# A change to a kernel

A Trainium2 kernel in raw Bass. Each change is traced through the code before it is run; then its result is given, and at the end why.

## The inputs

From the reference program:

~~~python
kernel_name = 'mk_decoder_postln_d2_seqx_r4_8726a9'
~~~

The reference program's inputs, by name, type and shape:

~~~text
x: float32 [4, 512, 256]
ctx_768: float32 [4, 64, 192]
mask_BxS2_bk0: bool [4, 64]
mask_BxS_bf1: bool [4, 512]
mask_BxS2_bf1: bool [4, 64]
L0_attn_W_qkv: float32 [256, 768]
L0_attn_b_qkv: float32 [768]
L0_attn_W_out: float32 [256, 256]
L0_attn_b_out: float32 [256]
L0_xattn_ln_x_g: float32 [192]
L0_xattn_ln_x_b: float32 [192]
L0_xattn_ln_l_g: float32 [256]
L0_xattn_ln_l_b: float32 [256]
L0_xattn_qn_g: float32 [64]
L0_xattn_kn_g: float32 [64]
L0_xattn_Wq: float32 [256, 256]
L0_xattn_Wkv: float32 [512, 192]
L0_xattn_Wlkv: float32 [512, 256]
L0_xattn_Wo: float32 [256, 256]
L0_xattn_bo: float32 [256]
L0_ffn_Wr: float32 [256, 8]
L0_ffn_W1: float32 [8, 256, 1024]
L0_ffn_W2: float32 [8, 1024, 256]
L1_attn_Wq: float32 [256, 1024]
L1_attn_Wk: float32 [256, 1024]
L1_attn_Wv: float32 [256, 1024]
L1_attn_pre_proj: float32 [16, 16]
L1_attn_post_proj: float32 [16, 16]
L1_attn_mem_k: float32 [16, 16, 64]
L1_attn_mem_v: float32 [16, 16, 64]
L1_attn_Wo: float32 [1024, 256]
L1_attn_bo: float32 [256]
L1_xattn_Wq: float32 [256, 128]
L1_xattn_Wk: float32 [192, 128]
L1_xattn_Wv: float32 [192, 256]
L1_xattn_W_film_in: float32 [256, 512]
L1_xattn_b_film_in: float32 [512]
L1_xattn_W_film_out: float32 [256, 512]
L1_xattn_b_film_out: float32 [512]
L1_xattn_g_norm_in: float32 [256]
L1_xattn_b_norm_in: float32 [256]
L1_xattn_g_norm_out: float32 [256]
L1_xattn_b_norm_out: float32 [256]
L1_xattn_g_ffn: float32 [256]
L1_xattn_b_ffn: float32 [256]
L1_xattn_W1: float32 [256, 1024]
L1_xattn_b1: float32 [1024]
L1_xattn_W2: float32 [1024, 256]
L1_xattn_b2: float32 [256]
L1_xattn_log_dt: float32 [256]
L1_xattn_A_re: float32 [256, 64]
L1_xattn_A_im: float32 [256, 64]
L1_xattn_C_re: float32 [256, 64]
L1_xattn_C_im: float32 [256, 64]
L1_xattn_D_skip: float32 [256]
L1_xattn_mod_gate: float32 []
L1_ffn_router_w: float32 [256, 64]
L1_ffn_router_b: float32 [64]
L1_ffn_w1: float32 [64, 256, 64]
L1_ffn_b1: float32 [64, 64]
L1_ffn_w2: float32 [64, 64, 256]
L1_ffn_b2: float32 [64, 256]
L1_ffn_sw1: float32 [2, 256, 512]
L1_ffn_sb1: float32 [2, 512]
L1_ffn_sw2: float32 [2, 512, 256]
L1_ffn_sb2: float32 [2, 256]
~~~

## The kernel

This version passes the check below. Parts that the changes do not touch are left out, as marked.

~~~python
from contextlib import ExitStack
import numpy as np
import concourse.bass as bass
from concourse import mybir
F32 = mybir.dt.float32
I32 = mybir.dt.int32
U8 = mybir.dt.uint8
ACT = mybir.ActivationFunctionType
ALU = mybir.AluOpType
AX = mybir.AxisListType
P = 128
B, S, D = 4, 512, 256
# ... lines 13 to 177 left out
        py = [ps(f"py{i}", [P, D]) for i in range(2)]
# ... lines 179 to 568 left out
        pC, py = misc[0:C, 0:2 * P].rearrange("p (a q) -> p a q", a=2), misc[:, D:2 * D]
# ... lines 570 to 909 left out
        before = sb("before", [P, P])
# ... lines 911 to 1073 left out
        py = [ps(f"py{i}", [P, D]) for i in range(2)]
# ... lines 1075 to 1169 left out
                        act.activation(h[j % 2][:, half * 512:half * 512 + 512], ph[half][:], ACT.Relu).then_inc(h_done, 1)
                def result(j):
                    act.wait_ge(y_full, j + 1)
                    if j >= 3:
                        act.wait_ge(y_stored[j % 3], 16 * (j // 3))
                    act.copy(ys[:, j % 3, :], py[j % 2][:]).then_inc(y_done, 1)
                rows(0)
                rows(1)
                relu(0)
                for j in range(SLOTS):
                    if j + 1 < SLOTS:
                        relu(j + 1)
                    result(j)
                    if j + 2 < SLOTS:
                        rows(j + 2)
                    c, k = j // K.PIECES, j % K.PIECES
                    if c < CHUNKS and k == 1:
                        K.growth(act, c)
                    if c < CHUNKS and k == 2:
                        K.waves(act, c)
            @block.vector
            def _(dve):
                for j in range(SLOTS):
                    if j >= 2:
                        dve.wait_ge(y_full, j - 1)
                    for half in range(2):
                        dve.wait_ge(h_turned, 2 * j + half + 1)
                        dve.tensor_copy(hT[j % 2][:, half * HF:half * HF + HF, :], pT[half][:]).then_inc(hT_ready, 1)
                    if j // K.PIECES < CHUNKS:
                        K.piece(dve, j // K.PIECES, j % K.PIECES)
H1, DH1 = 16, 64
INNER1 = H1 * DH1
MEM = 16
TOP1 = 64
R8 = P // H1
NR = P // R8
HIDE = -1e30
GONE = -3e38
ORDER = (0, 3, 1, 2)
KEYS1 = MEM + S
KK1 = INNER1 // P
CH1 = KEYS1 // P + 1
STEPS1 = NR // 2
GROUPS1 = B * NT
PAIRS1 = GROUPS1 * STEPS1
def l1_group(n):
    return n // NT, ORDER[n % NT]
def l1_tile(g):
    n, r = g // NR, g % NR
    i = ORDER[n % NT]
    return n, i, r, MEM + i * P + R8 * (r + 1)
def l1_units(k):
    b, pos, s = k // (NT * STEPS1), k // STEPS1 % NT, k % STEPS1
    if k == -1:
        return [("q", 0, m) for m in range(KK1)] + [("k", 0, m) for m in range(KK1)] + [("s", 0, j) for j in range(8)]
    if k < 0 or k >= PAIRS1:
        return []
    if pos == 0:
        return [("s", 1, 2 * s + a) for a in range(2)] if b == 0 and s < 4 else []
    if pos == 1:
        if s < 2:
            return [("v", b, 5 * s + m) for m in range(5)]
        j = (s - 2) % 3
        return [("s", NT * b + 2 + (s - 2) // 3, x) for x in ((0, 1, 2), (3, 4, 5), (6, 7))[j]]
    if b + 1 == B:
        return []
    if pos == 2:
        return ([("q", b + 1, 2 * s + a) for a in range(2)] if s < 4 else
                [("k", b + 1, 2 * (s - 6) + a) for a in range(2)] if s >= 6 else [])
    if s < 2:
        return [("k", b + 1, 2 * (s + 2) + a) for a in range(2)]
    if s < 4:
        return [("s", NT * (b + 1), 4 * (s - 2) + a) for a in range(4)]
    return [("s", NT * (b + 1) + 1, 2 * (s - 4) + a) for a in range(2)]
def l1_fills(unit):
    kind, n, j = unit
    return 1 if kind != "s" else 4 if l1_group(n)[1] == NT - 1 else 2
def l1_heads(k):
    n = k // STEPS1 - 1
    s = k % STEPS1
# ... lines 1250 to 1259 stand in the diff
        return [n]
    if n >= 1 and s == 0 and (n - 1) % NT != 0 and n - 1 < GROUPS1 - 1:
        return [n - 1]
    return []
def l1_attention(nc, G):
    with ExitStack() as ctx:
        sb, ps, sem = buffers(nc, ctx, "a1")
        wo = sb("wo", [P, KK1, D])
        w = sb("w", [P, KD, INNER1])
        xv = sb("xv", [P, KD, P])
        ones = sb("ones", [1, P])
        bo = sb("bo", [1, D])
        mv = sb("mv", [MEM, INNER1])
        cut = sb("cut", [P, R8])
        kpre = sb("kpre", [P, P])
        kpost = sb("kpost", [P, P])
        kp = sb("kp", [P, 4, P])
        kT = sb("kT", [P, KK1, KEYS1])
        qT = G.branch[:].rearrange("p t d -> p (t d)").rearrange("p (m s) -> p m s", m=KK1)
        v = sb("v", [P, CH1, INNER1])
        aT_small = sb("aT_small", [P, 2, H1, P])
        aT_large = sb("aT_large", [P, NT, H1, P])
        edge = sb("edge", [P, 2, H1, 2 * R8])
        stage = sb("stage", [P, 2, 2 * KEYS1])
        rows = sb("rows", [P, 4, KEYS1])
        mixed = sb("mixed", [P, 4, KEYS1])
        rest = sb("rest", [P, 2, KEYS1])
        least = sb("least", [P, 2])
        probs = sb("probs", [P, 4, CH1 * P])
        best = sb("best", [P, 2, TOP1 // 8, 8])
        negmax = sb("negmax", [P, 4])
        den = sb("den", [P, 4])
        rden = sb("rden", [P, 4])
        cT = sb("cT", [P, KK1, P])
        wk0 = aT_large[:].rearrange("p c h q -> p (c h q)")[:, 0:KD * INNER1].rearrange("p (k n) -> p k n", k=KD)
        psc = [ps(f"psc{i}", [P, 512]) for i in range(2)]
        pmix = ps("pmix", [P, 2, 512])
        pat = ps("pat", [P, 8, P])
        pO = [ps(f"pO{i}", [P, 512]) for i in range(2)]
        loaded, mk_loaded, w_loaded, wk_loaded = sem("loaded"), sem("mk_loaded"), sem("w_loaded"), sem("wk_loaded")
        kron, padded, v_padded = sem("kron"), sem("padded"), sem("v_padded")
        sc_full, sc_read, stage_out = sem("sc_full"), sem("sc_read"), [sem(f"stage_out{i}") for i in range(2)]
        rows_in = [sem(f"rows_in{i}") for i in range(4)]
        mix_full, mixed_ready, cut_done, top_ready = sem("mix_full"), sem("mixed_ready"), sem("cut_done"), sem("top_ready")
        neg_ready, sums_ready, kp_ready = sem("neg_ready"), sem("sums_ready"), sem("kp_ready")
        zeroed, post_full, aT_ready, o_full, o_read = (
            sem("zeroed"), sem("post_full"), sem("aT_ready"), sem("o_full"), sem("o_read"))
        dve_steps, found, compared, masked, inverted = (
            sem("dve_steps"), sem("found"), sem("compared"), sem("masked"), sem("inverted"))
        d = G.dram
        scale = DH1 ** -0.5
        BANK = 512
        HALF = KEYS1 // 2
        NG = 2 * PAIRS1
        LAST = TOP1 // 8 - 1
        def cuts(n):
            return [(0, n, 0)] if n <= BANK else [(0, HALF, 0), (HALF, n, 1)]
        def mix_banks(g):
            return {0, 1} if l1_tile(g)[3] > BANK else {g % 2}
        def chunks(g):
            return -(-l1_tile(g)[3] // P)
        def post_banks(g):
            return {0, 1} if chunks(g) > 4 else {g % 2}
        def before(g, banks):
            return max((x + 1 for x in range(max(g - 3, 0), g) if banks(x) & banks(g)), default=0)
        def searched(g):
            return l1_tile(g)[3] > TOP1
        def turned_over(g):
            return TOP1 < l1_tile(g)[3] <= TOP1 + 6 * R8
        def searches(g):
            return sum(searched(x) for x in range(g))
        def group_of_aT(n):
            return aT_small if ORDER[n % NT] < 2 else aT_large
        first_fill, first_unit = {}, {}
        fills, units = 0, 0
        for k in range(-1, PAIRS1):
            for u in l1_units(k):
                first_fill[u] = fills
                fills += l1_fills(u)
                if u[0] == "s":
# ... lines 1340 to 1345 left out
        with nc.Block() as block:
            @block.sync
            def _(sp):
                def weights(name, to, signal):
                    sp.dma_start(to, d[f"L1_attn_{name}"].rearrange("(k p) n -> p k n", p=P)).then_inc(signal, 16)
# ... lines 1351 to 1368 left out
                weights("Wq", w[:], w_loaded)
                weights("Wk", wk0, wk_loaded)
# ... lines 1371 to 1386 left out
                weights("Wv", w[:], w_loaded)
                for k in range(-3, PAIRS1):
# ... lines 1389 to 1394 left out
                    b, pos, s = k // (NT * STEPS1), k // STEPS1 % NT, k % STEPS1
                    if k >= 0 and b + 1 < B:
                        if (pos, s) == (1, 3):
                            sp.wait_ge(sc_full, fills_to(("v", b, 9)))
                            weights("Wq", w[:], w_loaded)
                        if (pos, s) == (2, 4):
                            sp.wait_ge(sc_full, fills_to(("q", b + 1, KK1 - 1)))
                            weights("Wk", w[:], w_loaded)
                        if (pos, s) == (3, 2):
                            sp.wait_ge(sc_full, fills_to(("k", b + 1, KK1 - 1)))
                            weights("Wv", w[:], w_loaded)
            LOADS = 16 * (1 + 2 * R8 + 3)
            @block.tensor
            def _(pe):
# ... lines 1409 to 1435 left out
                    for k in range(KD):
                        at = b * S + c * P - MEM
                        x = xv[:, k, :] if c == 0 else G.xT[:, k, at:at + rows_]
                        ins = pe.matmul(out[0:rows_, :], x, w[:, k, half], start=(k == 0), stop=(c > 0 and k == KD - 1))
                    if c == 0:
                        ins = pe.matmul(out[:], G.ident[0:MEM, :], mv[:, half], start=False, stop=True)
                    full(ins)
                def scores(n, j):
                    b, i = l1_group(n)
                    wd = MEM + (i + 1) * P
                    for a in range(2):
                        r = slice(64 * a, 64 * a + 64)
                        for lo, hi in ((0, wd),) if wd <= BANK else ((0, HALF), (HALF, wd)):
                            out = bank()
                            full(pe.matmul(out[:, 0:hi - lo], qT[r, j, i * P:(i + 1) * P], kT[r, j, lo:hi],
                                           start=True, stop=True))
                def mix(g):
                    wd = l1_tile(g)[3]
                    pe.wait_ge(rows_in[g % 4], 16 * (g // 4 + 1))
                    if before(g, mix_banks):
                        pe.wait_ge(mixed_ready, before(g, mix_banks))
                    for lo, hi, piece in cuts(wd):
                        at = piece if wd > BANK else g % 2
                        ins = pe.matmul(pmix[:, at, 0:hi - lo], kpre[:], rows[:, g % 4, lo:hi], start=True, stop=True)
                    ins.then_inc(mix_full, 1)
                def post(g):
                    pe.wait_ge(kp_ready, g + 1)
                    if before(g, post_banks):
                        pe.wait_ge(aT_ready, before(g, post_banks))
                    at = 0 if chunks(g) > 4 else 4 * (g % 2)
                    for c in range(chunks(g)):
                        ins = pe.matmul(pat[:, at + c, :], probs[:, g % 4, c * P:(c + 1) * P], kp[:, g % 4, :],
                                        start=True, stop=True)
                    ins.then_inc(post_full, 1)
                def heads(n, j):
                    b, i = l1_group(n)
                    if j % 4 == 0:
                        pe.wait_ge(aT_ready, NR * (n + 1))
                        pe.wait_ge(sc_read, fills_to(("v", b, 9)))
                        if n_out[0] >= 2:
                            pe.wait_ge(o_read, n_out[0] - 1)
                    out, aT = pO[n_out[0] % 2], group_of_aT(n)
                    at = (j % 4) * P
                    for c in range(i + 1):
                        for a in range(2):
                            h = 2 * j + a
                            pe.matmul(out[64 * a:64 * a + 64, at:at + P], v[:, c, h * DH1:(h + 1) * DH1], aT[:, c, h, :],
                                      start=(c == 0), stop=False)
                    for a in range(2):
                        h = 2 * j + a
                        ins = pe.matmul(out[64 * a:64 * a + 64, at + P - 2 * R8:at + P], v[:, i + 1, h * DH1:(h + 1) * DH1],
                                        edge[:, n % 2, h, :], start=False, stop=True)
                    if j % 4 == 3:
                        ins.then_inc(o_full, 1)
                        n_out[0] += 1
                def output(n):
                    b, i = l1_group(n)
                    pe.wait_ge(o_read, n_out[0])
                    out = pO[n_out[0] % 2]
                    for m in range(KK1):
                        pe.matmul(out[:, 0:D], cT[:, m, :], wo[:, m, :], start=(m == 0), stop=False)
                    pe.matmul(out[:, 0:D], ones[:], bo[:], start=False, stop=False)
                    pe.matmul(out[:, 0:D], G.ident[:], G.x[:, b * NT + i, :], start=False, stop=True).then_inc(o_full, 1)
                    n_out[0] += 1
                def side(k):
                    for kind, x, j in l1_units(k):
                        if kind == "s":
                            scores(x, j)
                        elif kind == "v":
                            values(x, j)
                        else:
                            project(kind, x, j)
                def products(k):
                    for n in l1_outs(k):
                        output(n)
                    for n, j in l1_heads(k):
                        heads(n, j)
                pe.wait_ge(mk_loaded, 32)
                side(-1)
                pe.wait_ge(loaded, LOADS)
# ... lines 1516 to 1522 stand in the diff
                        if k + 2 < PAIRS1:
                            mix(2 * (k + 2) + a)
# ... lines 1525 to 1532 stand in the diff
            @block.scalar
            def _(act):
                n_fill, n_out = [0], [0]
                def empty(to, columns):
                    act.wait_ge(sc_full, n_fill[0] + 1)
                    act.copy(to, psc[n_fill[0] % 2][columns]).then_inc(sc_read, 1)
                    n_fill[0] += 1
                def scores(u):
                    _, n, j = u
                    b, i = l1_group(n)
                    wd = MEM + (i + 1) * P
                    x = first_unit[u]
                    if x >= 2:
                        act.wait_ge(stage_out[x % 2], 16 * (x // 2))
                    for a in range(2):
                        for lo, hi in ((0, wd),) if wd <= BANK else ((0, HALF), (HALF, wd)):
                            empty(stage[:, x % 2, a * wd + lo:a * wd + hi], (slice(0, P), slice(0, hi - lo)))
                def values(b, m):
                    c, half = m // 2, slice(m % 2 * 512, m % 2 * 512 + 512)
                    n = NT * b - 1
                    if m == 0 and n >= 0:
                        act.wait_ge(o_full, 3 * n + 2)
                    if m == 0 and n < 0:
                        act.wait_ge(padded, 4)
                    rows_ = P if c < NT else MEM
                    empty(v[0:rows_, c, half], (slice(0, rows_), slice(0, 512)))
                def mixed_out(g):
                    wd = l1_tile(g)[3]
                    act.wait_ge(mix_full, g + 1)
                    if g >= 4 and searched(g - 4):
                        act.wait_ge(masked, searches(g - 3))
                    elif g >= 4:
                        act.wait_ge(sums_ready, g - 3)
                    for lo, hi, piece in cuts(wd):
                        at = piece if wd > BANK else g % 2
                        ins = act.activation(mixed[:, g % 4, lo:hi], pmix[:, at, 0:hi - lo], ACT.Copy,
                                             scale=-1.0 if turned_over(g) else 1.0)
                    ins.then_inc(mixed_ready, 1)
                def negated(g):
                    act.wait_ge(top_ready, g + 1)
                    top, sign = (least[:, g % 2:g % 2 + 1], 1.0) if turned_over(g) else (best[:, g % 2, 0, 0:1], -1.0)
                    act.activation(negmax[:, g % 4:g % 4 + 1], top, ACT.Identity, scale=sign * scale).then_inc(neg_ready, 1)
                def exps(g):
                    n, i, r, wd = l1_tile(g)
                    x = mixed[:, g % 4, 0:wd]
                    if searched(g):
                        act.wait_ge(masked, searches(g + 1))
                        x = probs[:, g % 4, 0:wd]
                    if g >= 4:
                        act.wait_ge(post_full, g - 3)
                    act.wait_ge(zeroed, 4 * n + min(r + 1, 4))
                    act.wait_ge(neg_ready, g + 1)
                    act.activation(probs[:, g % 4, 0:wd], x, ACT.Exp, bias=negmax[:, g % 4:g % 4 + 1],
                                   scale=-scale if turned_over(g) else scale,
                                   accum_out=den[:, g % 4:g % 4 + 1]).then_inc(sums_ready, 1)
                def post_out(g):
                    n, i, r, wd = l1_tile(g)
                    act.wait_ge(post_full, g + 1)
                    if r == 0 and n >= 2:
                        act.wait_ge(o_full, 3 * (n - 2) + 2)
                    at = 0 if chunks(g) > 4 else 4 * (g % 2)
                    q = slice(R8 * r, R8 * r + R8)
                    ins = act.copy(group_of_aT(n)[:, 0:i + 1, :, q],
                                   pat[:, at:at + i + 1, :].rearrange("p c (q h) -> p c h q", h=H1))
                    if chunks(g) > i + 1:
                        e = R8 * (r - NR + 2)
                        ins = act.copy(edge[:, n % 2, :, e:e + R8],
                                       pat[:, at + i + 1, :].rearrange("p (q h) -> p h q", h=H1))
                    ins.then_inc(aT_ready, 1)
                def heads(j):
                    if j % 4 == 3:
                        act.wait_ge(o_full, n_out[0] + 1)
                        act.copy(cT[:, j - 3:j + 1, :].rearrange("p m q -> p (m q)"), pO[n_out[0] % 2][:]
                                 ).then_inc(o_read, 1)
                        n_out[0] += 1
                def output(n):
                    b, i = l1_group(n)
                    act.wait_ge(o_full, n_out[0] + 1)
                    act.copy(G.x[:, b * NT + i, :], pO[n_out[0] % 2][:, 0:D]).then_inc(o_read, 1)
                    n_out[0] += 1
                def side(k):
                    for u in l1_units(k):
                        kind, x, j = u
                        if kind == "s":
                            scores(u)
                        elif kind == "v":
                            values(x, j)
                        else:
                            to = qT[:, j, :] if kind == "q" else kT[:, j, MEM:]
                            empty(to, (slice(0, P), slice(0, 512)))
                def products(k):
                    for n in l1_outs(k):
                        output(n)
# ... lines 1626 to 1634 stand in the diff
                            mixed_out(2 * (k + 1) + a)
                        if 0 <= k < PAIRS1:
                            negated(2 * k + a)
# ... lines 1638 to 1645 stand in the diff
            @block.gpsimd
            def _(pool):
                pool.memset(kpre[:], 0.0).then_inc(padded, 1)
                pool.memset(kpost[:], 0.0).then_inc(padded, 1)
                pool.memset(xv[:], 0.0).then_inc(padded, 1)
                pool.memset(v[:, NT, :], 0.0).then_inc(padded, 1)
                pool.memset(ones[:], 1.0).then_inc(kron, 1)
                pool.wait_ge(padded, 4)
                pool.wait_ge(loaded, LOADS)
                def weights(k):
                    for a in range(2):
                        g = 2 * k + a
                        pool.wait_ge(inverted, k + 1)
                        if g >= 4:
                            pool.wait_ge(post_full, g - 3)
                        pool.tensor_scalar(kp[:, g % 4, :], kpost[:], rden[:, g % 4:g % 4 + 1], None, ALU.mult
                                           ).then_inc(kp_ready, 1)
                for k in range(-1, PAIRS1):
                    n, s = k // STEPS1, k % STEPS1
                    if k >= 0 and n % NT == 0 and s == 2:
                        b = n // NT
                        if b >= 1:
                            pool.wait_ge(sc_full, fills_to(("v", b - 1, 1)))
                        pool.tensor_copy(xv[:, :, MEM:P], G.xT[:, :, b * S:b * S + P - MEM]).then_inc(v_padded, 1)
                    for a in range(2):
                        g = 2 * (k + 1) + a
                        if g < NG:
                            pool.wait_ge(mixed_ready, g + 1)
                            wd = l1_tile(g)[3]
                            x = mixed[:, g % 4, wd - R8:wd]
                            pool.tensor_tensor(x, x, cut[:], ALU.subtract if turned_over(g) else ALU.add
                                               ).then_inc(cut_done, 1)
                        g = 2 * k + a
                        if k >= 0 and s < 2:
                            if g >= 4:
# ... lines 1681 to 1688 stand in the diff
                            wd = l1_tile(g)[3]
                            p, x = probs[:, g % 4, 0:wd], mixed[:, g % 4, 0:wd]
                            if g >= 4:
                                pool.wait_ge(post_full, g - 3)
                            pool.wait_ge(zeroed, 4 * n + min(2 * s + a + 1, 4))
                            pool.wait_ge(found, searches(g + 1))
                            if turned_over(g):
                                ins = pool.tensor_scalar(p, x, best[:, a, LAST, 0:1], -HIDE, ALU.is_gt, ALU.mult)
                            else:
                                ins = pool.tensor_scalar(p, x, best[:, a, LAST, 7:8], HIDE, ALU.is_lt, ALU.mult)
                            ins.then_inc(compared, 1)
                    for a in range(2):
                        g = 2 * k + a
                        if k >= 0 and searched(g):
                            wd = l1_tile(g)[3]
# ... lines 1704 to 1709 stand in the diff
                count = [0]
                def signal(ins):
                    count[0] += 1
                    ins.then_inc(dve_steps, 1)
                    return count[0]
                def after(step):
                    dve.wait_ge(dve_steps, step)
                def invert(k):
                    x = slice(2 * k % 4, 2 * k % 4 + 2)
                    dve.wait_ge(sums_ready, 2 * k + 2)
                    if k >= 2:
                        dve.wait_ge(kp_ready, 2 * (k - 1))
                    dve.reciprocal(rden[:, x], den[:, x]).then_inc(inverted, 1)
                for pair in range(PAIRS1):
                    lanes = [(a, 2 * pair + a, l1_tile(2 * pair + a)[3]) for a in range(2)]
                    last = [0, 0]
                    rows_of = [mixed[:, g % 4, 0:wd] for _, g, wd in lanes]
                    over = turned_over(2 * pair)
                    rounds = [(wd - TOP1) // R8 if over else LAST for _, _, wd in lanes]
                    for a, g, wd in lanes:
                        dve.wait_ge(cut_done, g + 1)
                        if g >= 2:
                            dve.wait_ge(neg_ready, g - 1)
                        if over:
                            dve.tensor_reduce(least[:, a:a + 1], rows_of[a], AX.X, ALU.min).then_inc(top_ready, 1)
                            last[a] = signal(dve.max(best[:, a, 0, :], rows_of[a]))
# ... lines 1736 to 1743 stand in the diff
                            if q > rounds[a]:
                                continue
                            if q == 1 and not over:
                                dve.wait_ge(top_ready, g + 1)
                            else:
                                after(last[a])
                            last[a] = signal(dve.match_replace(
                                rest[:, a, 0:wd], best[:, a, q - 1, :], rows_of[a] if q == 1 else rest[:, a, 0:wd],
                                GONE))
                        for a, g, wd in lanes:
                            if q > rounds[a]:
                                continue
                            after(last[a])
                            if q < rounds[a]:
                                last[a] = signal(dve.max(best[:, a, q, :], rest[:, a, 0:wd]))
                            else:
# ... lines 1760 to 1767 stand in the diff
FR = 512
FT = FR // P
def s4d_spectrum(nc, G, kf):
    with ExitStack() as ctx:
        sb, ps, sem = buffers(nc, ctx, "ss")
        kl = sb("kl", [P, NT, D])
        dft = sb("dft", [P, NT, 2 * FR])
        pf = [ps(f"pf{i}", [P, 512]) for i in range(2)]
        loaded, spectrum, stored = sem("loaded"), sem("spectrum"), sem("stored")
        with nc.Block() as block:
            @block.sync
            def _(sp):
                sp.dma_start(kl[:], G.s4d_positions.rearrange("p (j d) -> p j d", j=NT)).then_inc(loaded, 16)
                sp.dma_start(dft[:], G.dram["c_dft"].rearrange("(k p) f -> p k f", p=P)).then_inc(loaded, 16)
            @block.scalar
            def _(act):
                for n in range(2 * FT):
                    act.wait_ge(spectrum, n + 1)
                    act.copy(kf[:, n, :], pf[n % 2][:, 0:D]).then_inc(stored, 1)
            @block.tensor
            def _(pe):
                pe.wait_ge(loaded, 32)
                for m in range(2 * FT):
                    if m >= 2:
                        pe.wait_ge(stored, m - 1)
                    for k in range(NT):
                        ins = pe.matmul(pf[m % 2][:, 0:D], dft[:, k, m * P:(m + 1) * P], kl[:, k, :],
                                        start=(k == 0), stop=(k == NT - 1))
                    ins.then_inc(spectrum, 1)
def modulation_attention(nc, G, cT):
    with ExitStack() as ctx:
        sb, ps, sem = buffers(nc, ctx, "ma")
        wq = sb("wq", [P, KD, HV * DV])
        wk = sb("wk", [PC, 2, HV * DV])
        wv = sb("wv", [PC, 2, D])
        vmask = sb("vmask", [1, B * C], U8)
        tmask = sb("tmask", [P, TT], U8)
        keep = sb("keep", [P, TT])
        hide = sb("hide", [1, B, HV, C])
        ones = sb("ones", [1, P])
        qT = sb("qT", [P, B * S])
        kd = sb("kd", [P, B, HV, C])
        v = sb("v", [C, B, D])
        sc = sb("sc", [P, 2, HV, C])
        rest = sb("rest", [P, 2, HV, C])
        best = sb("best", [P, TOPV // 8, HV, 8])
        e = sb("e", [P, 2, HV, C])
        den = sb("den", [P, HV])
        mean = sb("mean", [P, 2, C])
        mT = sb("mT", [C, B * S])
        pp = [ps(f"pp{i}", [P, 512]) for i in range(2)]
        psc = [ps(f"psc{i}", [P, 512]) for i in range(2)]
        pt = [ps(f"pt{i}", [P, 512]) for i in range(2)]
        loaded, hidden, cleared = sem("loaded"), sem("hidden"), sem("cleared")
        full, emptied, kfull, kready = sem("full"), sem("emptied"), sem("kfull"), sem("kready")
        scored, shifted, exped, meaned, turned, stored = (
            sem("scored"), sem("shifted"), sem("exped"), sem("meaned"), sem("turned"), sem("stored"))
        dve_steps, mixed, cstored = sem("dve_steps"), sem("mixed"), sem("cstored")
        d = G.dram
        scale = DV ** -0.5
        with nc.Block() as block:
            @block.sync
            def _(sp):
                sp.dma_start(wq[:], d["L1_xattn_Wq"].rearrange("(k p) n -> p k n", p=P)).then_inc(loaded, 16)
                sp.dma_start(wk[:], d["L1_xattn_Wk"].rearrange("(k p) n -> p k n", p=PC)).then_inc(loaded, 16)
                sp.dma_start(wv[:], d["L1_xattn_Wv"].rearrange("(k p) n -> p k n", p=PC)).then_inc(loaded, 16)
                sp.dma_start(vmask[:], d["mask_BxS2_bf1"].rearrange("(a b) c -> a (b c)", a=1)).then_inc(loaded, 16)
                with nc.allow_non_contiguous_dma(reason="2048 bytes of a mask onto partitions"):
                    for b in range(B):
                        sp.dma_start(tmask[:, b * NT:(b + 1) * NT],
                                     d["mask_BxS_bf1"][b].rearrange("(t p) -> p t", p=P)).then_inc(loaded, 16)
            @block.tensor
            def _(pe):
                pe.wait_ge(loaded, 128)
                for n in range(B):
                    if n >= 2:
                        pe.wait_ge(emptied, n - 1)
                    for k in range(KD):
                        ins = pe.matmul(pp[n % 2][:], wq[:, k, :], G.xT[:, k, n * S:(n + 1) * S],
                                        start=(k == 0), stop=(k == KD - 1))
# ... lines 1848 to 2029 left out
def convolve(nc, G, cT, kf):
    with ExitStack() as ctx:
# ... lines 2032 to 2046 left out
        py = [ps(f"py{i}", [P, 512]) for i in range(2)]
# ... lines 2048 to 2053 left out
        def pair(p, j):
            return G.branch[:, :, :].rearrange("p (b j) d -> p b j d", b=B)[:, 2 * p:2 * p + 2, j, :]
        with nc.Block() as block:
# ... lines 2057 to 2065 left out
            def _(pe):
                pe.wait_ge(loaded, 96)
                pe.wait_ge(one, 1)
                for p in range(2):
                    for m in range(FT):
# ... lines 2071 to 2073 left out
                        for c in range(2):
                            for k in range(NT):
                                f = (c * FT + m) * P
                                ins = pe.matmul(pf[n % 2][:, c, :], dft[:, k, f:f + P], pair(p, k),
# ... lines 2078 to 2094 left out
            def _(pool):
                pool.wait_ge(loaded, 96)
                for p in range(2):
# ... lines 2098 to 2105 left out
                    for j in range(NT):
# ... lines 2107 to 2109 left out
                        pool.tensor_tensor(sk[:, n % 2], pair(p, j), skip[:].unsqueeze(1).to_broadcast([P, 2, D]),
# ... lines 2111 to 2160 left out
        py = [ps(f"py{i}", [P, 512]) for i in range(4)]
# ... lines 2162 to 2280 left out
        py = [ps(f"py{i}", [P, 512]) for i in range(2)]
# ... lines 2282 to 2374 left out
        py = [ps(f"py{i}", [P, 512]) for i in range(NT)]
# ... lines 2376 to 2561 left out
~~~

## The check

Each version is built for the chip and then run in the instruction-level simulator with its race detector on. The run must end, and the outputs must be finite and agree with the reference within bounds. A version can fail by a data race, a semaphore race, a deadlock, NaN or inf, wrong values, a read of memory that it has not written, or a refusal by the build. The simulator fills memory that was never written with NaN and refuses most reads of bytes that still belong to an earlier tile. The race detector takes semaphore waits and drains, with what follows from them, as order. Queue order serves between TensorE's matmuls and transposes, except in the row-tile case below; on another engine it does not order a compute instruction's write after an earlier compute instruction's read, whatever the distance. It also counts as data races, when nothing orders them, two engines on one PSUM bank and 32-partition quadrant, reads included; two matmuls from different row tiles of one tiling mode into one bank and quadrant; and two Pool instructions in which different Q7 cores both read or both write the same 16 partitions, the cores being counted from each operand's start partition. A wait on an engine's compute instruction covers its earlier compute instructions. Most reads of SBUF or PSUM bytes last written under another tensor's name are refused, padding included.

## Change 1, to the kernel above

~~~diff
--- before.py
+++ after.py
@@ -1250,10 +1250,10 @@
     if n < 0 or n >= GROUPS1:
         return []
     if n == GROUPS1 - 1:
-        return [(n, j) for j in range(8)] if s == 0 else []
+        return [(n, j) for j in range(8)] if s == 1 else []
     if n % NT == 0:
         return [(n, 2 * (s - 2) + a) for a in range(2)] if 2 <= s < 6 else []
-    return [(n, s)]
+    return [] if s == 0 else [(n, s - 1)] if s < STEPS1 - 1 else [(n, s - 1), (n, s)]
 def l1_outs(k):
     n, s = k // STEPS1 - 1, k % STEPS1
     if n >= 0 and n % NT == 0 and s == 6:
@@ -1516,7 +1516,7 @@
                 pe.wait_ge(kron, 1)
                 def wide(k):
                     return 0 <= k < PAIRS1 and l1_tile(2 * k)[3] > BANK
-                for k in range(-2, PAIRS1 + 1):
+                for k in range(-2, PAIRS1 + 2):
                     if wide(k + 1):
                         mix(2 * (k + 1) + 1)
                     for a in range(1 if wide(k + 2) else 2):
@@ -1525,8 +1525,8 @@
                     if k >= 0:
                         side(k)
                     for a in range(2):
-                        if k >= 1:
-                            post(2 * (k - 1) + a)
+                        if k >= 2:
+                            post(2 * (k - 2) + a)
                     if k >= 0:
                         products(k)
                 output(GROUPS1 - 1)
@@ -1626,9 +1626,9 @@
                     for n, j in l1_heads(k):
                         heads(j)
                 side(-1)
-                for k in range(-1, PAIRS1 + 1):
+                for k in range(-1, PAIRS1 + 2):
                     for a in range(2):
-                        if k >= 1:
+                        if 1 <= k <= PAIRS1:
                             exps(2 * (k - 1) + a)
                     for a in range(2):
                         if k + 1 < PAIRS1:
@@ -1638,8 +1638,8 @@
                     if k >= 0:
                         side(k)
                     for a in range(2):
-                        if k >= 1:
-                            post_out(2 * (k - 1) + a)
+                        if k >= 2:
+                            post_out(2 * (k - 2) + a)
                     if k >= 0:
                         products(k)
                 output(GROUPS1 - 1)
@@ -1681,8 +1681,8 @@
                                 pool.wait_ge(post_full, g - 3)
                             i = l1_group(n)[1]
                             pool.memset(probs[:, g % 4, i * P:(i + 2) * P], 0.0).then_inc(zeroed, 1)
-                    if k >= 1:
-                        weights(k - 1)
+                    if k >= 2:
+                        weights(k - 2)
                     for a in range(2):
                         g = 2 * k + a
                         if k >= 0 and searched(g):
@@ -1704,6 +1704,7 @@
                             p, x = probs[:, g % 4, 0:wd], mixed[:, g % 4, 0:wd]
                             pool.wait_ge(compared, searches(g + 1))
                             pool.tensor_tensor(p, x, p, ALU.add).then_inc(masked, 1)
+                weights(PAIRS1 - 2)
                 weights(PAIRS1 - 1)
             @block.vector
             def _(dve):
@@ -1736,8 +1737,8 @@
                         else:
                             dve.max(best[:, a, 0, :], rows_of[a]).then_inc(top_ready, 1)
                     if lanes[0][2] <= TOP1:
-                        if pair >= 1:
-                            invert(pair - 1)
+                        if pair >= 2:
+                            invert(pair - 2)
                         continue
                     for q in range(1, max(rounds) + 1):
                         for a, g, wd in lanes:
@@ -1760,8 +1761,9 @@
                                 if searches(g - 1):
                                     dve.wait_ge(masked, searches(g - 1))
                                 dve.max(best[:, a, LAST, :], rest[:, a, 0:wd]).then_inc(found, 1)
-                        if q == min(rounds[0], TOP1 // 16) and pair >= 1:
-                            invert(pair - 1)
+                        if q == min(rounds[0], TOP1 // 16) and pair >= 2:
+                            invert(pair - 2)
+                invert(PAIRS1 - 2)
                 invert(PAIRS1 - 1)
 HV, DV = 4, 32
 TOPV = 32
~~~

### Trace

1. The hunks, in order.
- `l1_heads`: the head work of a group moves one step later. The last group goes from s == 0 to s == 1, and other groups start at s = 1 with two units at s = 7. This touches the aT buffers, `pO` and `cT`.
- PE loop: the range end becomes `PAIRS1 + 2`. `post(2 * (k - 1) + a)` becomes `post(2 * (k - 2) + a)` under k >= 2. This touches `pat`, `probs`, `kp` and `post_full`.
- ACT loop: the range is extended and `exps` is bounded to `1 <= k <= PAIRS1`. `post_out` moves to pair k-2. This touches `den`, `probs`, the aT buffers and `aT_ready`.
- Pool: `weights(k - 1)` becomes `weights(k - 2)` under k >= 2, touching `kp`, `kp_ready` and `inverted`. The tail adds `weights(PAIRS1 - 2)`.
- DVE: `invert(pair - 1)` becomes `invert(pair - 2)` in both places, and the tail adds `invert(PAIRS1 - 2)`. This touches `rden`, `den` and `inverted`.

2. Numbers. R8 = 128/16 = 8, NR = 16 and STEPS1 = 8. With B = 4 and NT = 4, GROUPS1 = 16, PAIRS1 = 128 and NG = 256. Pair k holds tiles 2k and 2k+1, and the slots are g % 4, so pair k reuses the slots of pair k-2. Posting two pairs late leaves a pair's slots occupied until the trip that wants them again.

3. `l1_heads`. For n = 1 (n % NT != 0), s runs over 1..6 giving (1,0)..(1,5), and s = 7 gives (1,6),(1,7). That is 8 units in order. The last group gives 8 units at s == 1, so k = 129, which `PAIRS1 + 2` covers. Group n's last pair is 8n+7, posted at trip 8n+9, which is s = 1 of the next block. `products(k)` follows `post` in that trip, so `pe.wait_ge(aT_ready, NR * (n + 1))` comes after its posts. ACT's `post_out` is likewise before its `products`. The group with n % NT == 0 starts at s = 2, which is later still. This part closes.

4. `den` and `rden`. `exps` of pair k writes `den` at ACT trip k+1, and `invert(k)` reads it at DVE pair k+2. The next writer of that slot is `exps` of pair k+2. It first waits `post_full, g - 3`, the post of pair k. That post waits `kp_ready`, which follows `inverted`, so the read precedes the write. `rden`: `invert(k)` waits `kp_ready, 2 * (k - 1)`, which covers both tiles of pair k-2. Both close.

5. `kp` and `pat`. `weights(k)` waits `post_full, g - 3` before overwriting slot g % 4. At trip k it writes pair k-2 and needs pair k-4 posted, which PE does at trip k-2. `post(g)` still waits `aT_ready` through `before(g, post_banks)`, and that depends on g and not on the trip. Closed.

6. Does ACT run into the later posts? At ACT trip k, `exps(2 * (k - 1) + a)` waits `post_full` for tile 2(k-1)+a-4, in pair k-3, which PE posts at trip k-1. For k = 3, g = 4 it waits `post_full` 1, and PE posts tile 0 at trip 2. That needs `kp_ready` 1 from `weights(0)` at Pool trip 2, which needs `inverted` 1 from DVE pair 2. Pair 2 has tiles with r = 4 and 5, widths 56 and 64, both <= TOP1, so it runs `invert(0)` in the narrow branch. The start of the pipeline moves.

7. Does Pool run into them? Two kinds of Pool write to `probs` wait for the slot's previous post. The compare at trip k, for g = 2k + a, has `pool.wait_ge(post_full, g - 3)`, the post of tile 2(k-2)+a. `weights(k - 2)` stands ahead of it in the same trip. PE's post can therefore get its `kp_ready` first, and this one is satisfiable. Example k = 3: `weights(0)` was at trip 2 and `weights(1)` is at trip 3, raising `kp_ready` to 4. The compare for g = 6 wants `post_full` 3, which needs `kp_ready` 3. Fine.

8. The other write is the clearing memset, under `if k >= 0 and s < 2:`. It sits in the first `for a` loop, ahead of `weights(k - 2)`:
`if g >= 4:` / `pool.wait_ge(post_full, g - 3)` / `pool.memset(probs[:, g % 4, ...], 0.0).then_inc(zeroed, 1)`.
At trips 0 and 1, g <= 3, so there is no wait. Trips 2 to 7 have s >= 2, so there is no memset. The next is trip k = 8: s = 0, n = 1, g = 16, and the wait is `post_full` >= 13.

9. Which post gives 13? `post_full` rises only in `post`, once per tile, so the thirteenth is tile 12, in pair 6. `post(12)` begins with `pe.wait_ge(kp_ready, g + 1)`, that is 13. `kp_ready` rises only in `weights`, two per pair. Pool trips 2..7 ran `weights(0)`..`weights(5)`, giving 12. `weights(6)` is the call at trip 8, written after the memset loop. Pool therefore waits for `post(12)`, while `post(12)` waits for an increment Pool issues later on its own queue.

10. Could anything else release it? The tail calls `weights(PAIRS1 - 2)` and `weights(PAIRS1 - 1)` come after the whole loop. DVE's `inverted` does not raise `kp_ready`. An engine's queue does not pass a blocked wait to reach a later instruction: the Trainium skill on PSUM describes the GpSimdE queue as strict FIFO. In the old order, `weights(6)` ran at trip 7, before trip 8's memset, so the same wait was reachable. The cycle is closed for every schedule.

11. Does something fail earlier, in trips up to 8? The remaining `probs` writes before then wait for the slot's post (`exps`, and the compare for searched tiles), as in steps 6 and 7, or follow such a wait (the add, after its compare). In `mixed`, `mixed_out(g)` waits `masked` or `sums_ready` for g-4, unchanged and independent of the post. `negmax` keeps its order, since `negated` and `exps` did not move relative to each other. No unordered pair shows in the printed lines.

12. Weighing. The slot reuse is guarded by waits, so the added distance does not turn into a race. One of those waits now precedes, on the same engine, the instruction it ultimately depends on. The first meeting is Pool trip 8, tile 16: `post_full` stays at 12 or less against 13, with `kp_ready` at 12 against 13. PE, ACT and DVE then stall behind it. The forecast is a deadlock, certain on every schedule.

Verdict before the run: it deadlocks (chance of passing: 2 in 100).

### Result

The version deadlocked.

~~~text
DeadlockException: Deadlock detected!
simulate(): machine quiescent with 10 timeline(s) still parked — deadlock:
  Core 0: PL waits for PE, PE waits for PL.
  The program has branches, so an instruction said to be still to come may never run.
  Core 0: PL is stuck at I-18809 (Memset, kernel.py:1683): a1_post_full (Sem253) is 12 and must be >= 13. PE I-10584 (Matmult, kernel.py:1467) would add 1, but comes 1 instruction after I-10583, where PE is stuck; 243 more instructions would add to it.
  Core 0: PE is stuck at I-10583 (EventSemaphore, just before kernel.py:1467): a1_kp_ready (Sem251) is 12 and must be >= 13. PL I-18816 (TensorScalarPtr, kernel.py:1661) would add 1, but comes 4 instructions after I-18809, where PL is stuck; 243 more instructions would add to it.
  Core 0: DVE is stuck at I-21817 (EventSemaphore, just before kernel.py:1738): a1_cut_done (Sem247) is 19 and must be >= 20. PL I-18811 (TensorTensor, kernel.py:1676) would add 1, but comes 1 instruction after I-18809, where PL is stuck; 236 more instructions would add to it.
  Core 0: SP is stuck at I-9568 (DMACopy, kernel.py:1368): a1_mix_full (Sem245) is 22 and must be >= 23. PE I
~~~

## Trying a fix

Steps 8 and 9 found this fault. The Memset at line 1683, tile 16 of trip 8, wants `a1_post_full` 13 and has 12. PE wants `a1_kp_ready` 13, which line 1661 in `weights(6)` raises after it. `weights(k - 2)` must precede the memset.

~~~diff
--- before.py
+++ after.py
@@ -1676,4 +1676,7 @@
                             pool.tensor_tensor(x, x, cut[:], ALU.subtract if turned_over(g) else ALU.add
                                                ).then_inc(cut_done, 1)
+                    if k >= 2:
+                        weights(k - 2)
+                    for a in range(2):
                         g = 2 * k + a
                         if k >= 0 and s < 2:
@@ -1682,6 +1685,4 @@
                             i = l1_group(n)[1]
                             pool.memset(probs[:, g % 4, i * P:(i + 2) * P], 0.0).then_inc(zeroed, 1)
-                    if k >= 2:
-                        weights(k - 2)
                     for a in range(2):
                         g = 2 * k + a
~~~

Both cuts of pair k+1 come first, then `weights(k - 2)`, then the memsets. DVE reaches `invert(k - 2)` with cuts from Pool trip k-1, so `kp_ready` rises and PE can post pair k-2. A wide second post also needs `post_out` of its first tile, which ACT reaches without the memset. Waits before each overwrite stay. The remaining risk is a fault later than trip 8 or in a left-out line; a pass is likely. Chance of passing: 88 in 100.

The patched version passed the check.

The run confirms that with `weights(k - 2)` between the cuts and the memsets the check passes, past trip 8 and through the tails; the patched version was not run on a chip. The patch cures the cycle, keeps each wait and gives up no part of the change. It gives up only the place of the two memsets: both now follow both multiplications of `weights(k - 2)`, and the first also follows the second tile's cut. The printed lines show no other place to mend.

## Why change 1 failed

On an in-order queue, an instruction must not wait for a count whose increment depends on a later instruction of that same queue. Here the clearing memset waits for the slot's previous post, and that post needs the `weights` call of its pair.

Before the change, `weights(k - 1)` served that pair one trip earlier, which protected the same memset.

A chip would hang too (not run): the code's waits form a cycle, and the Trainium skill's PSUM page makes the GpSimdE queue strict FIFO.

The trace in hindsight. The forecast of a deadlock was right, and steps 8 to 10 decided it.

Step 11 is false where it calls the `mixed_out` wait "independent of the post". `masked` for tile g-4 follows its compare, and `sums_ready` follows `exps`; from tile 4 on both wait `post_full`, so for g >= 8 the wait needs post number g-7, that of tile g-8. This dependency closes no earlier cycle.

Step 1 is too broad about `l1_heads`: groups with n % NT == 0 still take two units at each s from 2 to 5, as step 3 implies, and unit (n, 7) of the other groups except the last stays at s = 7. This does not touch the forecast.

The deadlock left step 11's "No unordered pair" untested beyond the stall. The patched version's pass supports it for the simulator's check.

To carry over. When a pipeline stage is delayed by a trip, check each wait for that stage's signal on an in-order engine: the increment it ultimately needs must not come later on that same queue, including in trips where a conditional block such as a memset at s < 2 runs.
